# A change to a kernel

A Trainium2 kernel in raw Bass. Each change is traced through the code before it is run; then its result is given, and at the end why.

## The inputs

From the reference program:

~~~python
kernel_name = 'mk_seq_preln_d1_jaxref_r8_38cda3'
_drawn_inputs = setup_inputs
def setup_inputs(seed: int=0):
    np.random.seed(seed)
    _w = jnp.asarray
    def _L0_attn_setup():
        import jax, jax.numpy as jnp
        import numpy as np
        HEADS, D_MODEL, D_V = (16, 128, 64)
        D_K = D_MODEL // HEADS
        key = jax.random.key(seed)
        k1, k2, k3, k4, k5 = jax.random.split(key, 5)
        B, T = (2, 256)
        s = 1.0 / np.sqrt(D_MODEL)
        return {'x': jax.random.normal(k1, (B, T, D_MODEL), dtype=jnp.float32), 'Wq': jax.random.normal(k2, (D_MODEL, HEADS * D_K), dtype=jnp.float32) * s, 'Wk': jax.random.normal(k3, (D_MODEL, HEADS * D_K), dtype=jnp.float32) * s, 'Wv': jax.random.normal(k4, (D_MODEL, HEADS * D_V), dtype=jnp.float32) * s, 'Wo': jax.random.normal(k5, (HEADS * D_V, D_MODEL), dtype=jnp.float32) * (1.0 / np.sqrt(HEADS * D_V))}
    _L0_attn_in = _L0_attn_setup()
    def _L0_ffn_setup():
        import jax, jax.numpy as jnp
        import numpy as np
        NUM_EXPERTS = 8
        EXPERT_CAPACITY = 2.0
        key = jax.random.key(seed)
        k1, k2, k3, k4 = jax.random.split(key, 4)
        B, T, C, H, E = (4, 512, 128, 512, NUM_EXPERTS)
        x = jax.random.normal(k1, (B, T, C), jnp.float32)
        gate_w = jax.random.normal(k2, (C, E), jnp.float32) * 0.02
        w1 = jax.random.normal(k3, (E, C, H), jnp.float32) * 0.02
        w2 = jax.random.normal(k4, (E, H, C), jnp.float32) * 0.02
        return {'x': x, 'gate_w': gate_w, 'w1': w1, 'w2': w2}
    _L0_ffn_in = _L0_ffn_setup()
    _d = {'L0_attn_x': _L0_attn_in['x'], 'L0_attn_Wq': _L0_attn_in['Wq'], 'L0_attn_Wk': _L0_attn_in['Wk'], 'L0_attn_Wv': _L0_attn_in['Wv'], 'L0_attn_Wo': _L0_attn_in['Wo'], 'L0_ffn_gate_w': _L0_ffn_in['gate_w'], 'L0_ffn_w1': _L0_ffn_in['w1'], 'L0_ffn_w2': _L0_ffn_in['w2']}
    _x0 = _d['L0_attn_x']
    _d['L0_attn_x'] = jax.random.normal(jax.random.fold_in(jax.random.key(seed), 1), (16, 256, 128), dtype=_x0.dtype)
    del _x0
    return _d
def setup_inputs(seed=0):
    import zlib
    import numpy as np
    out = dict(_drawn_inputs(seed))
    spreads = {}
    factors = {'L0_ffn_gate_w': 5.358, 'L0_ffn_w1': 4.79, 'L0_ffn_w2': 4.711}
    for name, (base, spread) in spreads.items():
        noise = np.random.default_rng([zlib.crc32(name.encode()), seed]).standard_normal(out[name].shape)
        drawn = base * np.exp(spread * noise) if base else spread * noise
        out[name] = jnp.asarray(drawn.astype(out[name].dtype))
    for name, factor in factors.items():
        out[name] = (out[name] * factor).astype(out[name].dtype)
    return out
~~~

## The kernel

This version passes the check below. Parts that the changes do not touch are left out, as marked.

~~~python
import numpy as np
import concourse.bass as bass
from concourse import mybir
from contextlib import ExitStack
F32 = mybir.dt.float32
F32R = mybir.dt.float32r
BF16 = mybir.dt.bfloat16
U32 = mybir.dt.uint32
ALU = mybir.AluOpType
ACT = mybir.ActivationFunctionType
AX = mybir.AxisListType
P = 128
B, T, D = 16, 256, 128
TB = T // P
H, DK, DV = 16, 8, 64
HG = 4
G = H // HG
ROWS = P // HG
HALF = P // 2
UNITS = B * G
E, FF = 8, 512
CAP = 2 * T // E
HC = FF // P
EPS = 1e-5
MASKED = -1e30
RING = 2
EP = E // 2
QB = 4
LB = 2
LOADS = B // LB
LAST = B - QB
PASS = B // 2
STATIC = 10
GATHERED_AMID = {7: (8, 9)}
GATHERED_AFTER = {7: (10, 11)}
W1_UNIT = 62
TOP_UNITS = {**{u: (u - 45,) for u in range(45, 48)}, **{u: (2 * u - 93, 2 * u - 92) for u in range(48, 58)}}
TOPS_AHEAD = {4: range(6, 10), 5: range(15, 23)}
TOPS_BEHIND = {3: range(0, 6), 4: range(10, 15)}
LAST_PLACES_AT = 12
GATHERED_AT = {1: (5,), 2: (6,), 3: (7,), 8: (12,), 9: (13,), 10: (14,), 11: (15,)}
def has(index, n):
    return not isinstance(index, int) or 0 <= index < n
def await_count(engine, sem, count):
    if not isinstance(count, int) or count > 0:
        engine.wait_ge(sem, count)
def bcast(ap, axis, n):
    ap = ap.unsqueeze(axis)
    shape = list(ap.shape)
    shape[axis] = n
    return ap.broadcast_to(shape)
def f32(ap):
    return ap.bitcast(F32)
def block_kernel(nc, x, w_q, w_k, w_v, w_o, gate_w, w1, w2, out):
    x_tiles = x.rearrange("b (t p) d -> p (b t) d", p=P)
    out_tiles = out.rearrange("b (t p) d -> p (b t) d", p=P)
    with ExitStack() as ctx:
        def sb(name, shape, dt=F32, scope=ctx):
            return scope.enter_context(nc.sbuf_tensor(name, shape, dt))
        def ps(name, shape):
            return ctx.enter_context(nc.psum_tensor(name, shape, F32))
        def sem(name):
            return ctx.enter_context(nc.semaphore(name))
# ... lines 64 to 89 left out
        is_low = sb("is_low", [P, 2])
        hi_sign = sb("hi_sign", [P, 2])
# ... lines 92 to 102 left out
        with nc.sbuf_tensor("w1_raw", [P, E, FF], F32) as w1_raw:
# ... lines 104 to 106 left out
            def sa(name, shape, dt=F32):
                return sb(name, shape, dt, early)
# ... lines 109 to 149 left out
        q_rows = [nc.dram_tensor(f"q_rows{r}", [H, DK, 4, T], F32).ap() for r in range(RING)]
        k_rows = [nc.dram_tensor(f"k_rows{r}", [H, DK, 4, T], F32).ap() for r in range(RING)]
        tok_rows = nc.dram_tensor("tok_rows", [P, CAP], BF16).ap()
        s0_ps = ps("s0_ps", [P, HG, P])
        s1_ps = ps("s1_ps", [P, HG, T])
        t_ps = [ps(f"t_ps{r}", [P, 512]) for r in range(RING)]
        ctx_ps = ps("ctx_ps", [P, 2, T])
        misc_ps = [ps(f"misc_ps{r}", [P, 512]) for r in range(RING)]
# ... lines 158 to 163 left out
        last_halves = [to[:, 0:T].rearrange("p (a d) -> p a d", a=2) for to in (misc_ps[1], s1_ps[:, 0, :])]
        last_out_ps = [to.rearrange("p (t a d) -> p t a d", t=TB, a=2)
                       for to in (misc_ps[0][:, :], s0_ps[:, :, :].rearrange("p i q -> p (i q)"),
                                  t_ps[0][:, :], misc_ps[1][:, :])]
        last_place = [half for part in (xin_hi[0], xin_lo[0]) for half in
                      (part[:, 0:EP, :, :].rearrange("p e q s -> p e (q s)"),
                       part[:, EP:E, :, :].rearrange("p e q s -> p e (q s)"))]
        own_w_hi, own_w_lo = [k_diag[1][:, 0, k, :].rearrange("p (w c) -> p w c", w=2) for k in range(2)]
        own_hi = k_diag[1][:, 0, 2:4, :]
        own_ps = misc_ps[1][:, :].rearrange("p (w t) -> p w t", w=2)
        def w2_of(e):
            return w2_first[:, e, :, :] if e < EP else w2_rest[:, e - EP, :, :]
        def out_ps_of(b):
            return out_ps if b < LAST else last_out_ps[b - LAST]
        def place_of(b):
            return place[b % RING][:, :, :] if b < LAST else last_place[b - LAST]
        XPARTS = (0, 1, 4, 8, 12, 16)
        x_loaded = [sem(f"x_loaded{i}") for i in range(len(XPARTS) - 1)]
        wqk_loaded = sem("wqk_loaded")
# ... lines 183 to 186 left out
        zeroed = [sem(f"zeroed{r}") for r in range(RING)]
# ... lines 188 to 198 left out
        xT_ready = sem("xT_ready")
        qk_done = sem("qk_done")
        qk_hi_done = sem("qk_hi_done")
        qk_lo_done = sem("qk_lo_done")
        qk_stored = sem("qk_stored")
        zeroed_own = sem("zeroed_own")
        signs = sem("signs")
        own_w = sem("own_w")
        own_done = sem("own_done")
        own_hi_done = sem("own_hi_done")
        own_ready = sem("own_ready")
        qk_loaded = sem("qk_loaded")
        group_loaded = sem("group_loaded")
        v_done = sem("v_done")
        v_ready = sem("v_ready")
        s0_done = sem("s0_done")
        s1_done = sem("s1_done")
        max0 = sem("max0")
        max1 = sem("max1")
# ... lines 218 to 272 left out
        place_ready = sem("place_ready")
        out_done = sem("out_done")
        out_hi_added = sem("out_hi_added")
        out_ready = sem("out_ready")
        stored = sem("stored")
        QK_STORES = 16 * 4
        QK_LOADS = 16 * (1 + HG)
        Q_HI, Q_LO = (0, q_rows, slice(0, 2)), (0, q_rows, slice(2, 4))
        K_HI, K_LO = (1, k_rows, slice(0, 4, 2)), (1, k_rows, slice(1, 4, 2))
        def store_rows(engine, b, source, rows):
            w, to, copies = rows
            engine.dma_start(to[b % RING].rearrange("h d r t -> (h d) r t")[:, copies, :],
                             bcast(f32(source[:, w, :]), 1, 2)).then_inc(qk_stored, 16)
        def batches(engine, batch):
            for b in range(4):
                batch(b, b % 2)
            with engine.Fori(2, STATIC // 2) as pair:
                for k in range(2):
                    batch(pair * 2 + k, k)
            for b in range(STATIC, B):
                batch(b, b % 2)
        def at(u, units):
            return isinstance(u, int) and u in units
        block = ctx.enter_context(nc.Block())
        @block.sync
        def _(sp):
            def load_x(i):
                part = slice(XPARTS[i] * TB, XPARTS[i + 1] * TB)
                sp.dma_start(x_all[:, part, :], x_tiles[:, part, :]).then_inc(x_loaded[i], 16)
            def load_rows(b, groups, loaded, heads=range(HG)):
                sp.dma_start(f32(qT[b % RING][:, groups, :]),
                             q_rows[b % RING].rearrange("(j i) d r t -> (i d r) j t", j=G)[:, groups, :]).then_inc(loaded, 16)
                for i in heads:
                    sp.dma_start(f32(k_diag[b % RING][i * ROWS:(i + 1) * ROWS, groups, i, :]),
                                 k_rows[b % RING].rearrange("(j i) d r t -> i (d r) j t", j=G)[i][:, groups, :]).then_inc(loaded, 16)
            w2_parts = w2.rearrange("e (k p) c -> p e k c", p=P)
            load_x(0)
            sp.dma_start(wv_raw[:, :], w_v).then_inc(wv_loaded, 16)
            load_x(1)
            sp.dma_start(wo_sb[:, :, :], w_o.rearrange("(c p) n -> p c n", p=P)).then_inc(wo_loaded, 16)
            sp.dma_start(gate_sb[:, :], gate_w).then_inc(wo_loaded, 16)
            for b in range(B):
                sp.wait_ge(qk_hi_done, b + 1)
                await_count(sp, qk_loaded, QK_LOADS * (b - 1))
                if b in (2, 3):
                    sp.wait_ge(group_loaded, QK_LOADS * (b - 1))
                store_rows(sp, b, qk_hi, Q_HI)
                if b > 0:
                    store_rows(sp, b, qk_hi, K_HI)
                sp.wait_ge(qk_lo_done, b + 1)
                store_rows(sp, b, qk_lo, Q_LO)
                if b > 0:
                    store_rows(sp, b, qk_lo, K_LO)
                sp.wait_ge(qk_stored, QK_STORES * (b + 1))
                if b < RING:
                    sp.wait_ge(zeroed[b], 3 + b)
                await_count(sp, s1_done, G * (b - 1))
                if b == 0:
                    load_rows(b, slice(1, 2), group_loaded)
                    load_rows(b, slice(2, G), qk_loaded)
                elif b == 1:
                    load_rows(b, slice(0, 1), group_loaded)
                    load_rows(b, slice(1, G), qk_loaded)
                else:
                    load_rows(b, slice(0, G), qk_loaded)
                if b == 1:
                    for i in range(2, len(XPARTS) - 1):
                        load_x(i)
# ... lines 341 to 345 left out
            def store_toks(p):
                part = slice(p * HALF, (p + 1) * HALF)
                sp.wait_ge(row_ready[p], 1)
                sp.dma_start(tok_rows[part, :], tok_row[:, :]).then_inc(row_stored, 16)
                sp.wait_ge(row_stored, 16 * (p + 1))
            def load_toks(i):
                await_count(sp, pick_ready, (i - 1) * LB)
                if i < RING:
                    sp.wait_ge(qk_done, B)
                    sp.wait_ge(xT_done, B)
                    sp.wait_ge(wv_lo_done, 1)
                sp.dma_start(toks[i % RING][:, :, :],
                             bcast(rows[i * LB:(i + 1) * LB, :], 0, P)).then_inc(toks_loaded[i], 16)
            store_toks(0)
            load_toks(0)
# ... lines 361 to 378 left out
        def _(pool):
# ... lines 380 to 402 left out
            def half_products():
                lower, upper = slice(0, HALF), slice(HALF, P)
                for rows, a in ((lower, 0), (upper, 1)):
                    nc.gpsimd.tensor_copy(half_masks[rows, 0, :], causal_halves[rows, a, :])
                    nc.gpsimd.tensor_copy(half_masks[rows, 1, :], causal_halves[rows, a, :])
                nc.gpsimd.tensor_copy(half_rows[lower, 0, :], ident_bf[lower, :])
                nc.gpsimd.tensor_copy(half_rows[upper, 0, :], low_rows_of[upper, 0, :])
                nc.gpsimd.tensor_copy(half_rows[lower, 1, :], low_rows_of[lower, 1, :])
                nc.gpsimd.tensor_copy(half_rows[upper, 1, :], ident_bf[upper, :]).then_inc(halves, 1)
                pool.wait_ge(halves, 4)
                for at in (HALF - 1, P - 1):
                    nc.gpsimd.affine_select(out=half_masks[:, 1, :], in_=half_masks[:, 1, :], compare_op=ALU.not_equal,
                                            fill=MASKED, base=-at, pattern=[[0, HALF]], channel_multiplier=1).then_inc(halves, 1)
                    nc.gpsimd.affine_select(out=half_rows[:, 1, lower], in_=half_rows[:, 1, lower], compare_op=ALU.not_equal,
                                            fill=1.0, base=-at, pattern=[[0, HALF]], channel_multiplier=1).then_inc(halves, 1)
                    nc.gpsimd.affine_select(out=half_rows[:, 1, upper], in_=half_rows[:, 1, upper], compare_op=ALU.not_equal,
                                            fill=0.0, base=-at, pattern=[[0, HALF]], channel_multiplier=1).then_inc(halves, 1)
                    pool.wait_ge(halves, 7 if at < HALF else 10)
            def norm1_scale(b):
                pool.wait_ge(stats1, b + 1)
                nc.gpsimd.tensor_tensor(var1[:, :], mv1[:, :, 1], eps_sb[:, :], ALU.add).then_inc(var1_done, 1)
                pool.wait_ge(var1_done, b + 1)
                nc.gpsimd.tensor_tensor(rstd1[:, :], var1[:, :], neg_half[:, :], ALU.pow).then_inc(rstd1_done, 1)
            def norm_scale(b):
                pool.wait_ge(stats2, b + 1)
                nc.gpsimd.tensor_tensor(var2[:, :], mv2[:, :, 1], eps_sb[:, :], ALU.add).then_inc(var2_done, 1)
                pool.wait_ge(var2_done, b + 1)
                nc.gpsimd.tensor_tensor(rstd2[:, :], var2[:, :], neg_half[:, :], ALU.pow).then_inc(rstd2_done, 1)
            def split_w1(e):
                pool.wait_ge(w1_hi_done, e // 2 + 1)
                nc.gpsimd.tensor_tensor(w1_lo[:, e, :], w1_raw[:, e, :], f32(w1_hi[:, e, :]),
                                        ALU.subtract).then_inc(w1_ready, 1)
            def batch(b, par):
                for j in range(G):
                    u, r = b * G + j, j % RING
                    if j == 1 and has(b + 2, B):
                        norm1_scale(b + 2)
                    if j == 0 and has(b - 2, B):
                        norm_scale(b - 2)
                    if has(u, UNITS):
                        pool.wait_ge(inv0, u + 1)
                        await_count(pool, t_done, (u - 1) * 3)
                        nc.gpsimd.tensor_tensor(
                            probn[r][:, 0:HG * P].rearrange("p (i k) -> p i k", i=HG),
                            prob[r][:, 0:HG * P].rearrange("p (i k) -> p i k", i=HG),
                            bcast(inv[:, r, 0, :], 2, P), ALU.mult).then_inc(normed, 1)
                    if has(u, UNITS):
                        pool.wait_ge(inv1, u + 1)
                        nc.gpsimd.tensor_tensor(
                            probn[r][:, HG * P:].rearrange("p (i k) -> p i k", i=HG),
                            prob[r][:, HG * P:].rearrange("p (i k) -> p i k", i=HG),
                            bcast(inv[:, r, 1, :], 2, T), ALU.mult).then_inc(normed, 1)
            mask_shapes()
            norm1_scale(0)
            pool.wait_ge(rstd1_done, 1)
            half_products()
            norm1_scale(1)
            pool.wait_ge(w_hi, 3)
            nc.gpsimd.tensor_tensor(wv_lo[:, :], wv_raw[:, :], f32(wv_hi[:, :]), ALU.subtract).then_inc(wv_lo_done, 1)
            for j in range(2, G):
                nc.gpsimd.tensor_scalar(k_diag[1][:, j, :, :].rearrange("p i t -> p (i t)"),
                                        eps_sb[:, 0:1].broadcast_to([P, HG * T]), 0.0, None, ALU.mult).then_inc(zeroed[1], 1)
            nc.gpsimd.iota(tok_no[:, :], pattern=[[P, TB]], base=0, channel_multiplier=1,
                           allow_small_or_imprecise_dtypes=True).then_inc(numbered, 1)
            nc.gpsimd.iota(col_no[:, :], pattern=[[1, T]], base=0, channel_multiplier=0,
                           allow_small_or_imprecise_dtypes=True).then_inc(numbered, 1)
            batches(pool, batch)
            norm_scale(B - 2)
# ... lines 471 to 475 left out
            for m in range(B - 1):
                parts = y_parts[m // QB % RING]
                pool.wait_ge(y_hi_ready, m + 1)
                nc.gpsimd.tensor_tensor(parts[:, :, m % EP, 1, :], y_sb[m % RING][:, :, :],
                                        f32(parts[:, :, m % EP, 0, :]), ALU.subtract).then_inc(y_lo_ready, 1)
        @block.scalar
        def _(act):
# ... lines 483 to 485 left out
            for w in range(2):
                nc.scalar.activation(wqk_hi[:, w, :], wqk_raw[:, w, :], ACT.Copy,
                                     scale=(DK ** -0.5 if w == 0 else 1.0)).then_inc(w_hi, 1)
            def zero_keys(r, j, done):
                act.wait_ge(consts, 4)
                nc.scalar.activation(k_diag[r][:, j, :, :].rearrange("p i t -> p (i t)"),
                                     eps_sb[:, 0:1].broadcast_to([P, HG * T]), ACT.Copy, scale=0.0).then_inc(done, 1)
            def repeat_weights():
                act.wait_ge(w_hi, 2)
                for w in range(2):
                    nc.scalar.activation(own_w_hi[:, w, :].rearrange("p (i r d) -> p i r d", i=HG, r=4),
                                         bcast(f32(wqk_hi[:, w, 0:HG * DK]).rearrange("p (i d) -> p i d", i=HG), 2, 4),
                                         ACT.Copy).then_inc(own_w, 1)
            def split_norms(b, par, source=misc_ps[0]):
                act.wait_ge(xT_done, b + 1)
                nc.scalar.activation(xT_hi[par][:, :], source[:, 0:T], ACT.Copy).then_inc(xT_hi_done, 1)
            def split_qk(b):
                act.wait_ge(qk_done, b + 1)
                await_count(act, qk_stored, QK_STORES * b)
                nc.scalar.activation(qk_hi[:, :, :], misc_ps[0][:, :].rearrange("p (a t) -> p a t", a=2),
                                     ACT.Copy).then_inc(qk_hi_done, 1)
            def copy_values(w, q, vb, source=misc_ps[0]):
                act.wait_ge(v_done, w + 1)
                await_count(act, ctx_done, w - q - G)
                nc.scalar.activation(v_sb[vb][:, q % 2, (q // 2) * 512:(q // 2 + 1) * 512],
                                     source[:, :], ACT.Copy).then_inc(v_ready, 1)
            def exps(r, block_, scores, keys, first, done):
                for i in range(HG):
                    last = nc.scalar.activation(
                        prob[r][:, first + i * keys:first + (i + 1) * keys], scores[:, i, :], ACT.Exp,
                        bias=neg_max[:, r, block_, i:i + 1], accum_out=sums[:, r, block_, i:i + 1])
                last.then_inc(done, 1)
            def copy_turned(w, rm):
                act.wait_ge(t_done, w * 3 + 1)
                await_count(act, ctx_done, w - 1)
                nc.scalar.activation(probT[rm][:, 0:512], t_ps[rm][:, :], ACT.Copy).then_inc(t_act, 1)
            def copy_turned_late(w, rm):
                act.wait_ge(t_done, w * 3 + 2)
                nc.scalar.activation(probT[rm][:, 512:1024], t_ps[1 - rm][:, :], ACT.Copy).then_inc(t_act, 1)
            def copy_xg(b):
                act.wait_ge(xn2_ready, b + 1)
                nc.scalar.activation(xg_hi[:, bass.ds(b * TB, TB), :], xn2[:, :, :], ACT.Copy).then_inc(xg_hi_done, 1)
            def split_w1(ep):
                pair = slice(2 * ep, 2 * ep + 2)
                if ep == 0:
                    act.wait_ge(w1_loaded, 16)
                    act.wait_ge(s1_done, UNITS - G)
                    act.wait_ge(s0_done, UNITS - G)
                nc.scalar.activation(w1_hi[:, pair, :], w1_raw[:, pair, :], ACT.Copy).then_inc(w1_hi_done, 1)
            def weights(p):
                act.wait_ge(route[p], 2)
                nc.scalar.activation(shifted[:, :, :], shifted[:, :, :], ACT.Exp).then_inc(weight_done[p], 1)
            def copy_xin(b):
                act.wait_ge(pick_done, b + 1)
                if b == 0:
                    act.wait_ge(s1_done, UNITS)
                    act.wait_ge(s0_done, UNITS)
                await_count(act, h_done, (b // QB - 1) * 16)
                nc.scalar.activation(xin_hi[b // QB % RING][:, :, b % QB, :], pick_ps[b % RING],
                                     ACT.Copy).then_inc(xin_hi_ready, 1)
            def gelu(n, k):
                act.wait_ge(h_done, 4 * n + k + 1)
                nc.scalar.activation(hT[n % RING][:, k // 2, 2 * (k % 2):2 * (k % 2) + 2, :],
                                     h_ps[k % 2], ACT.Gelu).then_inc(h_ready, 1)
            def split_y(m):
                act.wait_ge(y_ready, m + 1)
                if m == 0:
                    act.wait_ge(ctx_done, UNITS)
                    act.wait_ge(t_done, 3 * UNITS)
                await_count(act, out_done, (m // QB - 1) * QB)
                nc.scalar.activation(y_parts[m // QB % RING][:, :, m % EP, 0, :], y_sb[m % RING][:, :, :],
                                     ACT.Copy).then_inc(y_hi_ready, 1)
            def batch(b, par):
                for j in range(G):
                    u = b * G + j
                    r1, r2, rm = (j + 1) % RING, j % RING, (j + 1) % RING
                    if has(u + 1, UNITS):
                        act.wait_ge(max0, u + 2)
                        await_count(act, normed, u * 2)
                        exps(r1, 0, s0_ps, P, 0, exp0)
                    if at(u, (1,)):
                        copy_values(1, 1, 0, misc_ps[1])
                    if j == 2 and has(b + 2, B):
                        split_norms(b + 2, par)
                    if j == 3 and has(b + 2, B):
                        split_qk(b + 2)
                    if has(u - 1, UNITS):
                        copy_turned(u - 1, rm)
                    if at(u, (63,)):
                        copy_xin(0)
                    if has(u + 1, UNITS):
                        act.wait_ge(max1, u + 2)
                        exps(r1, 1, s1_ps, T, HG * P, exp1)
                    if has(u - 1, UNITS):
                        copy_turned_late(u - 1, rm)
                    if at(u, (63,)):
                        copy_xin(1)
                    if at(u, (1,)):
                        copy_values(2, 2, 0)
                    if has(u + 2, UNITS) and not at(u, (0,)):
                        copy_values(u + 2, (j + 2) % G, par if j < 2 else 1 - par)
                    if j == 1 and has(b - 2, B):
                        copy_xg(b - 2)
                    if at(u, (41,)):
                        weights(0)
                    if at(u, (W1_UNIT,)):
                        split_w1(0)
            repeat_weights()
            split_norms(0, 0)
            zero_keys(0, 0, zeroed_own)
            act.wait_ge(wv_loaded, 16)
            nc.scalar.activation(wv_hi[:, :], wv_raw[:, :], ACT.Copy).then_inc(w_hi, 1)
            split_qk(0)
            act.wait_ge(qk_hi_done, 1)
            store_rows(act, 0, qk_hi, K_HI)
            act.wait_ge(qk_lo_done, 1)
            store_rows(act, 0, qk_lo, K_LO)
            zero_keys(0, 3, zeroed[0])
            act.wait_ge(own_ready, 1)
            zero_keys(1, 0, zeroed[1])
            split_norms(1, 1, misc_ps[1])
            act.wait_ge(max0, 1)
            exps(0, 0, s0_ps, P, 0, exp0)
            act.wait_ge(max1, 1)
            exps(0, 1, s1_ps, T, HG * P, exp1)
            split_qk(1)
            copy_values(0, 0, 0, misc_ps[1])
            batches(act, batch)
            copy_turned(63, 1)
            copy_xin(2)
            copy_turned_late(63, 1)
            split_w1(1)
            copy_xin(3)
            nc.scalar.activation(holds_gelu[:, :], eps_sb[:, 0:1], ACT.Gelu)
            copy_xg(B - 2)
            for n in range(B + 2):
# ... lines 622 to 624 left out
                if n < B:
                    if n == 0:
                        act.wait_ge(v_done, UNITS)
                    if n == 1:
                        act.wait_ge(wo_done, UNITS)
                        act.wait_ge(qk_stored, QK_STORES * B)
                    await_count(act, y_done, n - 1)
                    for k in range(4):
# ... lines 633 to 659 left out
        def _(dve):
            def norm_stats(src, bn, mv, bn_done, bn_count, stats_done):
                nc.vector.memset(holds_wait[:, :], 0.0)
                for tb in range(TB):
                    last = nc.vector.bn_stats(bn[:, tb, :], src(tb))
                last.then_inc(bn_done, 1)
                dve.wait_ge(bn_done, bn_count)
                nc.vector.memset(holds_wait[:, :], 0.0)
                for tb in range(TB):
                    last = nc.vector.bn_aggr(mv[:, tb, :], bn[:, tb, :])
                last.then_inc(stats_done, 1)
            def norm(dst, src, mv, rstd, done):
                for tb in range(TB):
                    last = nc.vector.tensor_scalar(dst[:, tb, :], src(tb), mv[:, tb, 0:1], rstd[:, tb:tb + 1],
                                                   ALU.subtract, ALU.mult)
                last.then_inc(done, 1)
            def split_qk_weights():
                dve.wait_ge(w_hi, 2)
                nc.vector.scalar_tensor_tensor(out=wqk_lo[:, 0, :], in0=wqk_raw[:, 0, :], scalar=DK ** -0.5,
                                               in1=f32(wqk_hi[:, 0, :]), op0=ALU.mult, op1=ALU.subtract).then_inc(w_lo, 1)
                nc.vector.tensor_tensor(wqk_lo[:, 1, :], wqk_raw[:, 1, :], f32(wqk_hi[:, 1, :]),
                                        ALU.subtract).then_inc(w_lo, 1)
            def sign_copies():
                dve.wait_ge(consts2, 1)
                for w, low in enumerate((ident[:, :].rearrange("p (a l c) -> p a l c", a=HG, l=2)[:, :, 1, :],
                                         ident[:, :].rearrange("p (a l c) -> p a l c", a=2 * HG, l=2)[:, :, 1, :])):
                    nc.vector.tensor_reduce(out=is_low[:, w:w + 1], in_=low, axis=AX.XY, op=ALU.add).then_inc(signs, 1)
                dve.wait_ge(signs, 2)
                nc.vector.tensor_scalar(hi_sign[:, :], is_low[:, :], -2.0, 1.0, ALU.mult, ALU.add).then_inc(signs, 1)
            def repeat_weights():
                dve.wait_ge(w_lo, 2)
                for w in range(2):
                    nc.vector.tensor_copy(own_w_lo[:, w, :].rearrange("p (i r d) -> p i r d", i=HG, r=4),
                                          bcast(wqk_lo[:, w, 0:HG * DK].rearrange("p (i d) -> p i d", i=HG), 2, 4)
                                          ).then_inc(own_w, 1)
            def split_own():
                dve.wait_ge(own_done, 1)
                dve.wait_ge(signs, 3)
                for w in range(2):
                    nc.vector.tensor_scalar(own_hi[:, w, :], own_ps[:, w, :], hi_sign[:, w:w + 1], None,
                                            ALU.mult).then_inc(own_hi_done, 1)
                dve.wait_ge(own_hi_done, 2)
                dve.wait_ge(zeroed_own, 1)
                nc.vector.scalar_tensor_tensor(out=qT[0][:, 0, :], in0=own_ps[:, 0, :], scalar=is_low[:, 0:1],
                                               in1=f32(own_hi[:, 0, :]), op0=ALU.mult, op1=ALU.add)
                for i in range(HG):
                    rows = slice(i * ROWS, (i + 1) * ROWS)
                    last = nc.vector.scalar_tensor_tensor(out=k_diag[0][rows, 0, i, :], in0=own_ps[rows, 1, :],
                                                          scalar=is_low[rows, 1:2], in1=f32(own_hi[rows, 1, :]),
                                                          op0=ALU.mult, op1=ALU.add)
                last.then_inc(own_ready, 1)
            def zero_keys(r, j):
                dve.wait_ge(consts, 4)
                nc.vector.tensor_scalar(k_diag[r][:, j, :, :].rearrange("p i t -> p (i t)"),
                                        eps_sb[:, 0:1].broadcast_to([P, HG * T]), 0.0, None, ALU.mult).then_inc(zeroed[r], 1)
            def norm1(b):
                dve.wait_ge(rstd1_done, b + 1)
                await_count(dve, xT_done, b)
                norm(xn1, lambda tb: x_all[:, b * TB + tb, :], mv1, rstd1, xn1_ready)
            def split_norms(b, par, source=misc_ps[0]):
                dve.wait_ge(xT_hi_done, b + 1)
                nc.vector.tensor_tensor(xT_lo[par][:, :], source[:, 0:T], f32(xT_hi[par][:, :]),
                                        ALU.subtract).then_inc(xT_ready, 1)
            def split_qk(b):
                dve.wait_ge(qk_hi_done, b + 1)
                nc.vector.tensor_tensor(qk_lo[:, :, :], misc_ps[0][:, :].rearrange("p (a t) -> p a t", a=2),
                                        f32(qk_hi[:, :, :]), ALU.subtract).then_inc(qk_lo_done, 1)
            def add_x(b):
                tiles = bass.ds(b * TB, TB)
                dve.wait_ge(wo_done, (b + 1) * G)
                nc.vector.tensor_tensor(x_all[:, tiles, :], misc_ps[1][:, 0:T].rearrange("p (t d) -> p t d", t=TB),
                                        x_all[:, tiles, :], ALU.add).then_inc(x1_ready, 1)
            def norm2_stats(b):
                dve.wait_ge(x1_ready, b + 1)
                await_count(dve, rstd2_done, b)
                norm_stats(lambda tb: x_all[:, b * TB + tb, :], bn6b, mv2, bn2_done, b + 1, stats2)
            def norm2(b):
                dve.wait_ge(rstd2_done, b + 1)
                await_count(dve, x2T_done, b)
                await_count(dve, xg_lo_done, b)
                norm(xn2, lambda tb: x_all[:, b * TB + tb, :], mv2, rstd2, xn2_ready)
            def copy_gate(b, source):
                dve.wait_ge(gate_done, b + 1)
                nc.vector.tensor_copy(gate_logit[:, bass.ds(b * TB, TB), :],
                                      source[:, 0:TB * E].rearrange("p (t e) -> p t e", t=TB)).then_inc(gate_ready, 1)
            def copy_x2T(b, source):
                dve.wait_ge(x2T_done, b + 1)
                await_count(dve, gate_done, b)
                nc.vector.tensor_copy(xn2T[:, :], source[:, 0:T]).then_inc(x2T_ready, 1)
            def split_xg(b):
                dve.wait_ge(xg_hi_done, b + 1)
                tiles = bass.ds(b * TB, TB)
                nc.vector.tensor_tensor(xg_lo[:, tiles, :], xn2[:, :, :], f32(xg_hi[:, tiles, :]),
                                        ALU.subtract).then_inc(xg_lo_done, 1)
            def copy_context(w, r):
                dve.wait_ge(ctx_done, w + 1)
                await_count(dve, wo_done, w - 1)
                nc.vector.tensor_copy(ctxT[r][:, :, :], ctx_ps[:, :, :]).then_inc(ctx_ready, 1)
            def copy_turned(w, rm):
                dve.wait_ge(t_done, w * 3 + 3)
                await_count(dve, ctx_done, w - 1)
                nc.vector.tensor_copy(probT[rm][:, 1024:1536], t_ps[rm][:, :]).then_inc(t_dve, 1)
            def shift_logits(p):
                logits = gate_logit[:, p * PASS * TB:(p + 1) * PASS * TB, :]
                dve.wait_ge(gate_ready, (p + 1) * PASS)
                nc.vector.tensor_reduce(out=neg_top[:, :], in_=logits, axis=AX.X, op=ALU.max,
                                        negate=True).then_inc(route[p], 1)
                dve.wait_ge(route[p], 1)
                nc.vector.tensor_tensor(shifted[:, :, :], logits, bcast(neg_top[:, :], 2, E),
                                        ALU.add).then_inc(route[p], 1)
# ... lines 770 to 782 left out
            def copy_probs(p, source):
                dve.wait_ge(probsT_done[p], 1)
                nc.vector.tensor_copy(left[:, :], source).then_inc(rounds[p], 1)
# ... lines 786 to 797 left out
            def tops(p):
                dve.wait_ge(found[p], CAP // 8)
                at_ = top_at[:, :, :].rearrange("p k s -> p (k s)")
                if p == 1:
                    dve.wait_ge(row_stored, 16)
                    dve.wait_ge(twiceT_done[0], 1)
                nc.vector.tensor_copy(tok_row[:, :], at_).then_inc(row_ready[p], 1)
                nc.vector.tensor_copy(tok_twice[:, :, :], bcast(at_, 1, 2)).then_inc(twice_ready[p], 1)
                nc.vector.tensor_copy(prob_twice[:, :, :],
                                      bcast(top8[:, :, :].rearrange("p k s -> p (k s)"), 1, 2)).then_inc(twice_ready[p], 1)
            def slots(p):
                dve.wait_ge(twiceT_done[p], 1)
                for to, at_ in ((slot_tok, T), (slot_prob, T + HALF)):
                    by_pair = side_ps[:, at_:at_ + HALF].rearrange("p (b ep h) -> p h ep b", b=PASS, h=2)
                    for half in range(2):
                        rows = slice(half * CAP, (half + 1) * CAP)
                        nc.vector.tensor_copy(to[rows, :, p * PASS:(p + 1) * PASS],
                                              by_pair[rows, half, :, :]).then_inc(slots_ready[p], 1)
# ... lines 816 to 826 left out
            def split_xin(b):
                dve.wait_ge(xin_hi_ready, b + 1)
                if b == QB:
                    dve.wait_ge(normed, 2 * UNITS)
                await_count(dve, h_done, (b // QB - 1) * 16)
                nc.vector.tensor_tensor(xin_lo[b // QB % RING][:, :, b % QB, :], pick_ps[b % RING],
                                        f32(xin_hi[b // QB % RING][:, :, b % QB, :]), ALU.subtract).then_inc(xin_lo_ready, 1)
            def take_gathered(b):
                if b + 1 not in (PASS, PASS + 3, PASS + 4) and b + 1 < B:
                    picks(b + 1)
                split_xin(b)
# ... lines 838 to 849 left out
            def add_out(b):
                tiles = slice(b * TB, (b + 1) * TB)
                dve.wait_ge(out_done, b + 1)
                nc.vector.tensor_tensor(x_all[:, tiles, :], out_ps_of(b)[:, :, 0, :], x_all[:, tiles, :],
                                        ALU.add).then_inc(out_hi_added, 1)
                dve.wait_ge(out_hi_added, b + 1)
                nc.vector.tensor_tensor(x_all[:, tiles, :], out_ps_of(b)[:, :, 1, :], x_all[:, tiles, :],
                                        ALU.add).then_inc(out_ready, 1)
            def scale_y(m):
                dve.wait_ge(slots_ready[m // QB * QB // PASS], 4)
                dve.wait_ge(y_done, m + 1)
                if m == 0:
                    dve.wait_ge(normed, 2 * UNITS)
                await_count(dve, y_lo_ready, m - 1)
                chances = slot_prob[:, m % EP, m // QB * QB:(m // QB + 1) * QB]
                nc.vector.tensor_tensor(y_sb[m % RING][:, :, :], y_ps, bcast(chances, 2, D), ALU.mult).then_inc(y_ready, 1)
# ... lines 866 to 875 left out
            def add_last_half(tb):
                tile = x_all[:, (B - 1) * TB + tb, :]
                dve.wait_ge(last_half_done, tb + 1)
                nc.vector.tensor_tensor(tile, last_halves[tb][:, 0, :], tile, ALU.add).then_inc(last_half_added, 1)
                dve.wait_ge(last_half_added, tb + 1)
                nc.vector.tensor_tensor(tile, last_halves[tb][:, 1, :], tile, ALU.add).then_inc(last_half_ready, 1)
# ... lines 882 to 1050 left out
        @block.tensor
        def _(pe):
            pe.wait_ge(consts2, 3)
            def split_product(out_, w_h, w_l, x_h, x_l):
                nc.tensor.matmul(out_, w_h, x_h, start=True, stop=False)
                nc.tensor.matmul(out_, w_h, x_l, start=False, stop=False)
                return nc.tensor.matmul(out_, w_l, x_h, start=False, stop=True)
            def own_queries_keys():
                pe.wait_ge(own_w, 4)
                for w in range(2):
                    last = split_product(own_ps[:, w, :], own_w_hi[:, w, :], own_w_lo[:, w, :],
                                         xT_hi[0][:, :], xT_lo[0][:, :])
                last.then_inc(own_done, 1)
            def turn_first_norms(b, to=misc_ps[0]):
                pe.wait_ge(xn1_ready, b + 1)
                for tb in range(TB):
                    last = nc.tensor.transpose(to[:, tb * P:(tb + 1) * P], xn1[:, tb, :], ident[:, :])
                last.then_inc(xT_done, 1)
            def queries_keys(xb):
                for w in range(2):
                    last = split_product(misc_ps[0][:, w * T:(w + 1) * T], wqk_hi[:, w, :], wqk_lo[:, w, :],
                                         xT_hi[xb][:, :], xT_lo[xb][:, :])
                last.then_inc(qk_done, 1)
            def values(q, xb, to=misc_ps[0]):
                toks = slice((q % 2) * P, (q % 2 + 1) * P)
                cols = slice((q // 2) * 512, (q // 2 + 1) * 512)
                split_product(to[:, :], xT_hi[xb][:, toks], xT_lo[xb][:, toks],
                              wv_hi[:, cols], wv_lo[:, cols]).then_inc(v_done, 1)
            def first_scores(q, kb):
                nc.tensor.matmul(s0_ps[:, :, :], qT[kb][:, q, 0:P], k_diag[kb][:, q, :, 0:P], start=False, stop=True,
                                 skip_group_check=True).then_inc(s0_done, 1)
# ... lines 1082 to 1104 left out
            def turn_last(w, rm):
                pe.wait_ge(t_act, w * 2 + 1)
                q1 = probn[rm][:, HG * P:].rearrange("p (i k) -> p i k", i=HG)
                t = t_ps[rm][:, :].rearrange("p (i q) -> p i q", i=HG)
                for i in range(HG):
                    last = nc.tensor.transpose(t[:, i, :], q1[:, i, P:T], ident[:, :])
                last.then_inc(t_done, 1)
# ... lines 1112 to 1128 left out
            def project(w, g, r):
                for tb in range(TB):
                    for c in range(2):
                        last = nc.tensor.matmul(misc_ps[1][:, tb * D:(tb + 1) * D], ctxT[r][:, c, tb * P:(tb + 1) * P],
                                                wo_sb[:, 2 * g + c, :], start=(g == 0 and tb == 0 and c == 0),
                                                stop=(g == G - 1 and c == 1), skip_group_check=True)
                last.then_inc(wo_done, 1)
            def gate(b, to):
                for tb in range(TB):
                    last = nc.tensor.matmul(to[:, tb * E:(tb + 1) * E], xn2T[:, tb * P:(tb + 1) * P],
                                            gate_sb[:, :], start=True, stop=True)
                last.then_inc(gate_done, 1)
            def turn_norms(b, to):
                for tb in range(TB):
                    last = nc.tensor.transpose(to[:, tb * P:(tb + 1) * P], xn2[:, tb, :], ident[:, :])
                last.then_inc(x2T_done, 1)
            def turn_probs(p, to):
                pe.wait_ge(route[p], 5)
                for tb in range(TB):
                    last = nc.tensor.transpose(to[:, tb * P:(tb + 1) * P], probs[:, tb, :, :].rearrange("p b e -> p (b e)"),
                                               ident[:, :])
                last.then_inc(probsT_done[p], 1)
            def turn_tops(p):
                pe.wait_ge(twice_ready[p], 2)
                nc.tensor.transpose(side_ps[:, T:T + HALF], tok_twice[:, :, :].rearrange("p h s -> p (h s)"), ident[0:HALF, 0:HALF])
                nc.tensor.transpose(side_ps[:, T + HALF:T + P], prob_twice[:, :, :].rearrange("p h s -> p (h s)"),
                                    ident[0:HALF, 0:HALF]).then_inc(twiceT_done[p], 1)
# ... lines 1156 to 1200 left out
            def out_product(b, pairs):
                for tb in range(TB):
                    for ep in pairs:
                        last = nc.tensor.matmul(out_ps_of(b)[:, tb, :, :], place_of(b)[:, ep, tb * P:(tb + 1) * P],
                                                y_parts[b // QB % RING][:, b % QB, ep, :, :],
                                                start=(ep == 0 and (b < LAST or tb == 0)), stop=(ep == EP - 1),
                                                skip_group_check=b >= LAST)
                return last
            def batch(b, par):
                for j in range(G):
# ... lines 1211 to 1265 left out
                    if has(u + 2, UNITS):
                        w, q = u + 2, (j + 2) % G
                        xb = par if j < 2 else 1 - par
                        if at(u, (0,)):
                            pe.wait_ge(qk_lo_done, 2)
                        else:
                            await_count(pe, v_ready, w)
                        if at(u, (44,)):
                            pe.wait_ge(rounds[0], 1)
                        if j == 0:
                            await_count(pe, gate_ready, b - 2 if has(b - 3, B) else 0)
                        if j == 1:
                            await_count(pe, x2T_ready, b - 1 if has(b - 2, B) else 0)
                        if j == 2 and has(b + 2, B):
                            pe.wait_ge(xT_ready, b + 3)
                        if j == 3 and has(b + 2, B):
                            pe.wait_ge(qk_lo_done, b + 3)
                        values(q, xb)
            turn_first_norms(0)
            pe.wait_ge(w_hi, 2)
            pe.wait_ge(w_lo, 2)
            pe.wait_ge(xT_ready, 1)
            queries_keys(0)
            own_queries_keys()
            nc.tensor.matmul(s0_ps[:, :, :], ident_bf[:, :], bcast(causal[:, :], 1, HG), start=True, stop=True)
            pe.wait_ge(own_ready, 1)
            first_scores(0, 0)
            turn_first_norms(1, misc_ps[1])
            pe.wait_ge(halves, 10)
            second_scores(0, 0)
            pe.wait_ge(xT_ready, 2)
            pe.wait_ge(qk_lo_done, 1)
            queries_keys(1)
            pe.wait_ge(w_hi, 3)
            pe.wait_ge(wv_lo_done, 1)
            values(0, 0, misc_ps[1])
            pe.wait_ge(group_loaded, QK_LOADS)
            pe.wait_ge(filled0, 1)
            first_scores(1, 0)
# ... lines 1305 to 1385 left out
INPUTS = ["L0_attn_x", "L0_attn_Wq", "L0_attn_Wk", "L0_attn_Wv", "L0_attn_Wo",
          "L0_ffn_gate_w", "L0_ffn_w1", "L0_ffn_w2"]
def kernel(**inputs):
# ... lines 1389 to 1392 left out
    for name in INPUTS:
        a = np.ascontiguousarray(inputs[name])
        arrays[f"in_{name}"] = a
        aps.append(nc.dram_tensor(f"in_{name}", a.shape, mybir.dt.from_np(a.dtype), kind="ExternalInput").ap())
    result = nc.dram_tensor("out_0", [B, T, D], F32, kind="ExternalOutput").ap()
# ... lines 1398 to 1401 left out
~~~

## The check

Each version is built for the chip and then run in the instruction-level simulator with its race detector on. The run must end, and the outputs must be finite and agree with the reference within bounds. A version can fail by a data race, a semaphore race, a deadlock, NaN or inf, wrong values, a read of memory that it has not written, or a refusal by the build. The simulator fills memory that was never written with NaN and refuses most reads of bytes that still belong to an earlier tile.

## Change 1, to the kernel above

~~~diff
--- before.py
+++ after.py
@@ -170,7 +170,7 @@
                        part[:, EP:E, :, :].rearrange("p e q s -> p e (q s)"))]
         own_w_hi, own_w_lo = [k_diag[1][:, 0, k, :].rearrange("p (w c) -> p w c", w=2) for k in range(2)]
         own_hi = k_diag[1][:, 0, 2:4, :]
-        own_ps = misc_ps[1][:, :].rearrange("p (w t) -> p w t", w=2)
+        own_ps = [misc_ps[1][:, 0:T], t_ps[0][:, 0:T]]
         def w2_of(e):
             return w2_first[:, e, :, :] if e < EP else w2_rest[:, e - EP, :, :]
         def out_ps_of(b):
@@ -205,7 +205,11 @@
         signs = sem("signs")
         own_w = sem("own_w")
         own_done = sem("own_done")
-        own_hi_done = sem("own_hi_done")
+        own_q_hi_done = sem("own_q_hi_done")
+        own_k_hi_done = sem("own_k_hi_done")
+        own_k_done = sem("own_k_done")
+        own_keys_ready = sem("own_keys_ready")
+        group_stored = sem("group_stored")
         own_ready = sem("own_ready")
         qk_loaded = sem("qk_loaded")
         group_loaded = sem("group_loaded")
@@ -279,10 +283,11 @@
         QK_LOADS = 16 * (1 + HG)
         Q_HI, Q_LO = (0, q_rows, slice(0, 2)), (0, q_rows, slice(2, 4))
         K_HI, K_LO = (1, k_rows, slice(0, 4, 2)), (1, k_rows, slice(1, 4, 2))
-        def store_rows(engine, b, source, rows):
+        def store_rows(engine, b, source, rows, heads=slice(0, H), done=qk_stored):
             w, to, copies = rows
-            engine.dma_start(to[b % RING].rearrange("h d r t -> (h d) r t")[:, copies, :],
-                             bcast(f32(source[:, w, :]), 1, 2)).then_inc(qk_stored, 16)
+            part = slice(heads.start * DK, heads.stop * DK)
+            engine.dma_start(to[b % RING].rearrange("h d r t -> (h d) r t")[part, copies, :],
+                             bcast(f32(source[part, w, :]), 1, 2)).then_inc(done, 16)
         def batches(engine, batch):
             for b in range(4):
                 batch(b, b % 2)
@@ -316,19 +321,27 @@
                 await_count(sp, qk_loaded, QK_LOADS * (b - 1))
                 if b in (2, 3):
                     sp.wait_ge(group_loaded, QK_LOADS * (b - 1))
-                store_rows(sp, b, qk_hi, Q_HI)
-                if b > 0:
+                if b == 0:
+                    group, rest = slice(HG, 2 * HG), slice(2 * HG, H)
+                    store_rows(sp, b, qk_hi, K_HI, group, group_stored)
+                    sp.wait_ge(qk_lo_done, b + 1)
+                    store_rows(sp, b, qk_lo, K_LO, group, group_stored)
+                    for source, rows in ((qk_hi, Q_HI), (qk_hi, K_HI), (qk_lo, Q_LO), (qk_lo, K_LO)):
+                        store_rows(sp, b, source, rows, rest)
+                    sp.wait_ge(group_stored, QK_STORES)
+                    sp.wait_ge(zeroed[b], 1)
+                    load_rows(b, slice(1, 2), group_loaded)
+                else:
+                    store_rows(sp, b, qk_hi, Q_HI)
                     store_rows(sp, b, qk_hi, K_HI)
-                sp.wait_ge(qk_lo_done, b + 1)
-                store_rows(sp, b, qk_lo, Q_LO)
-                if b > 0:
+                    sp.wait_ge(qk_lo_done, b + 1)
+                    store_rows(sp, b, qk_lo, Q_LO)
                     store_rows(sp, b, qk_lo, K_LO)
                 sp.wait_ge(qk_stored, QK_STORES * (b + 1))
                 if b < RING:
                     sp.wait_ge(zeroed[b], 3 + b)
                 await_count(sp, s1_done, G * (b - 1))
                 if b == 0:
-                    load_rows(b, slice(1, 2), group_loaded)
                     load_rows(b, slice(2, G), qk_loaded)
                 elif b == 1:
                     load_rows(b, slice(0, 1), group_loaded)
@@ -458,6 +471,7 @@
             half_products()
             norm1_scale(1)
             pool.wait_ge(w_hi, 3)
+            pool.wait_ge(own_ready, 1)
             nc.gpsimd.tensor_tensor(wv_lo[:, :], wv_raw[:, :], f32(wv_hi[:, :]), ALU.subtract).then_inc(wv_lo_done, 1)
             for j in range(2, G):
                 nc.gpsimd.tensor_scalar(k_diag[1][:, j, :, :].rearrange("p i t -> p (i t)"),
@@ -496,6 +510,16 @@
                     nc.scalar.activation(own_w_hi[:, w, :].rearrange("p (i r d) -> p i r d", i=HG, r=4),
                                          bcast(f32(wqk_hi[:, w, 0:HG * DK]).rearrange("p (i d) -> p i d", i=HG), 2, 4),
                                          ACT.Copy).then_inc(own_w, 1)
+            def split_own_keys():
+                act.wait_ge(own_done, 1)
+                act.wait_ge(signs, 3)
+                nc.scalar.activation(own_hi[:, 1, :], own_ps[1], ACT.Copy, scale=hi_sign[:, 1:2]).then_inc(own_k_hi_done, 1)
+            def own_keys():
+                act.wait_ge(own_k_done, 1)
+                for i in range(2, HG):
+                    rows = slice(i * ROWS, (i + 1) * ROWS)
+                    last = nc.scalar.activation(k_diag[0][rows, 0, i, :], f32(own_hi[rows, 1, :]), ACT.Copy)
+                last.then_inc(own_keys_ready, 1)
             def split_norms(b, par, source=misc_ps[0]):
                 act.wait_ge(xT_done, b + 1)
                 nc.scalar.activation(xT_hi[par][:, :], source[:, 0:T], ACT.Copy).then_inc(xT_hi_done, 1)
@@ -597,10 +621,13 @@
             nc.scalar.activation(wv_hi[:, :], wv_raw[:, :], ACT.Copy).then_inc(w_hi, 1)
             split_qk(0)
             act.wait_ge(qk_hi_done, 1)
-            store_rows(act, 0, qk_hi, K_HI)
+            store_rows(act, 0, qk_hi, Q_HI, slice(HG, 2 * HG), group_stored)
+            split_own_keys()
             act.wait_ge(qk_lo_done, 1)
-            store_rows(act, 0, qk_lo, K_LO)
+            store_rows(act, 0, qk_lo, Q_LO, slice(HG, 2 * HG), group_stored)
+            own_keys()
             zero_keys(0, 3, zeroed[0])
+            act.wait_ge(own_keys_ready, 1)
             act.wait_ge(own_ready, 1)
             zero_keys(1, 0, zeroed[1])
             split_norms(1, 1, misc_ps[1])
@@ -693,20 +720,20 @@
                                           bcast(wqk_lo[:, w, 0:HG * DK].rearrange("p (i d) -> p i d", i=HG), 2, 4)
                                           ).then_inc(own_w, 1)
             def split_own():
-                dve.wait_ge(own_done, 1)
+                dve.wait_ge(own_done, 2)
                 dve.wait_ge(signs, 3)
-                for w in range(2):
-                    nc.vector.tensor_scalar(own_hi[:, w, :], own_ps[:, w, :], hi_sign[:, w:w + 1], None,
-                                            ALU.mult).then_inc(own_hi_done, 1)
-                dve.wait_ge(own_hi_done, 2)
+                nc.vector.tensor_scalar(own_hi[:, 0, :], own_ps[0], hi_sign[:, 0:1], None, ALU.mult).then_inc(own_q_hi_done, 1)
+                dve.wait_ge(own_k_hi_done, 1)
+                nc.vector.scalar_tensor_tensor(out=own_hi[:, 1, :], in0=own_ps[1], scalar=is_low[:, 1:2],
+                                               in1=f32(own_hi[:, 1, :]), op0=ALU.mult, op1=ALU.add).then_inc(own_k_done, 1)
+                dve.wait_ge(own_q_hi_done, 1)
+                nc.vector.scalar_tensor_tensor(out=qT[0][:, 0, :], in0=own_ps[0], scalar=is_low[:, 0:1],
+                                               in1=f32(own_hi[:, 0, :]), op0=ALU.mult, op1=ALU.add)
+                dve.wait_ge(own_k_done, 1)
                 dve.wait_ge(zeroed_own, 1)
-                nc.vector.scalar_tensor_tensor(out=qT[0][:, 0, :], in0=own_ps[:, 0, :], scalar=is_low[:, 0:1],
-                                               in1=f32(own_hi[:, 0, :]), op0=ALU.mult, op1=ALU.add)
-                for i in range(HG):
+                for i in range(2):
                     rows = slice(i * ROWS, (i + 1) * ROWS)
-                    last = nc.vector.scalar_tensor_tensor(out=k_diag[0][rows, 0, i, :], in0=own_ps[rows, 1, :],
-                                                          scalar=is_low[rows, 1:2], in1=f32(own_hi[rows, 1, :]),
-                                                          op0=ALU.mult, op1=ALU.add)
+                    last = nc.vector.tensor_copy(k_diag[0][rows, 0, i, :], f32(own_hi[rows, 1, :]))
                 last.then_inc(own_ready, 1)
             def zero_keys(r, j):
                 dve.wait_ge(consts, 4)
@@ -1057,10 +1084,9 @@
                 return nc.tensor.matmul(out_, w_l, x_h, start=False, stop=True)
             def own_queries_keys():
                 pe.wait_ge(own_w, 4)
-                for w in range(2):
-                    last = split_product(own_ps[:, w, :], own_w_hi[:, w, :], own_w_lo[:, w, :],
-                                         xT_hi[0][:, :], xT_lo[0][:, :])
-                last.then_inc(own_done, 1)
+                for w in (1, 0):
+                    split_product(own_ps[w], own_w_hi[:, w, :], own_w_lo[:, w, :],
+                                  xT_hi[0][:, :], xT_lo[0][:, :]).then_inc(own_done, 1)
             def turn_first_norms(b, to=misc_ps[0]):
                 pe.wait_ge(xn1_ready, b + 1)
                 for tb in range(TB):
@@ -1289,6 +1315,7 @@
             own_queries_keys()
             nc.tensor.matmul(s0_ps[:, :, :], ident_bf[:, :], bcast(causal[:, :], 1, HG), start=True, stop=True)
             pe.wait_ge(own_ready, 1)
+            pe.wait_ge(own_keys_ready, 1)
             first_scores(0, 0)
             turn_first_norms(1, misc_ps[1])
             pe.wait_ge(halves, 10)
~~~

### Trace

1. The hunks, in order.
 - `own_ps` becomes a list: `misc_ps[1][:, 0:T]` and `t_ps[0][:, 0:T]`, so two banks.
 - `own_hi_done` is replaced by `own_q_hi_done`, `own_k_hi_done`, `own_k_done`, `own_keys_ready` and `group_stored`.
 - `store_rows` gains `heads` and `done`, and slices both partitions and DRAM rows.
 - The sync loop at b = 0 stores group 1 first under `group_stored`, then heads 8 to 15 under `qk_stored`. It then waits and loads group 1 early.
 - The Pool engine gains a wait on `own_ready`.
 - ScalarE gains `split_own_keys` and `own_keys`. Its two DMAs now store Q rows of heads 4 to 7 under `group_stored`.
 - VectorE `split_own` shares the key work with ScalarE.
 - TensorE does w = 1 first with one increment per product, and waits on `own_keys_ready` as well.

2. Shapes of the new stores. `heads=slice(4, 8)` gives part 32:64, and `slice(8, 16)` gives 64:128. Heads 0 to 3 of batch 0 are no longer stored. The loads of batch 0 take groups `slice(1, 2)` and `slice(2, G)`, heads 4 to 7 and 8 to 15 under `"(j i) d r t"`. Group 0 is built on chip, so no unwritten DRAM row is read.

3. Counts. `group_stored` receives K_HI and K_LO from sync and Q_HI and Q_LO from ScalarE: 4 × 16 = 64 = `QK_STORES`. `qk_stored` receives four stores of the rest at b = 0, 64 again, so `QK_STORES * (b + 1)` still fits for every later b. Each wait is for the full sum, so an early part-completion cannot meet it.

4. Own products. PE writes `own_ps[1]` in t_ps[0], then `own_ps[0]` in misc_ps[1]. ScalarE waits `own_done` 1 and reads t_ps[0] while PE may write misc_ps[1]: different banks. VectorE waits `own_done` 2. Does VectorE read t_ps[0] together with ScalarE? `dve.wait_ge(own_k_hi_done, 1)` stands before its read of `own_ps[1]`, and its earlier read is of misc_ps[1]. No collision there.

5. Values. `own_hi[:, 1, :]` becomes ps × sign, then ps × is_low + that. A high row gives the rounded value, a low row ps minus it, the same as the old formula. The in-place update has the same elements in and out. Rows 0 to 63 are copied by VectorE after `own_k_done`, and rows 64 to 127 by ScalarE, each start partition a multiple of 32. The ScalarE write is issued after its `zero_keys(0, 0, zeroed_own)`, and ScalarE's own wait on `own_k_done` is transitively later than `own_k_hi_done`, an increment by a ScalarE instruction after the zeroing. The per-partition scale operand is a form that the Trainium skill's "ScalarE: Activation LUTs" allows.

6. Reuse of k_diag[1] group 0. `zero_keys(1, 0, zeroed[1])` overwrites own_hi and the repeated weights. It stands after waits on `own_keys_ready` and `own_ready`. PE's reads of the weights ended before `own_done` 2, on which VectorE waited. Both readers are covered.

7. Deadlock? `own_ready` needs `own_k_hi_done`, which ScalarE gives before its wait on `qk_lo_done`. So whichever of split_own and split_qk(0) VectorE runs first, ScalarE does not block it. The Pool wait on `own_ready` delays `wv_lo`, which PE wants only after `queries_keys(1)`. The masks and constants come earlier on Pool. No cycle appears in the printed lines.

8. `sp.wait_ge(zeroed[b], 1)` with b = 0 is meant for the zeroing of group 1. `zeroed[0]` is also incremented by ScalarE's `zero_keys(0, 3, zeroed[0])`. Can that one satisfy the wait first? It follows `own_keys`, which waits on VectorE's `own_k_done`. Where the zeroings of groups 1 and 2 stand on VectorE is in left-out lines. If they precede split_own, group 1 is zeroed first. This stays open and the verdict does not rest on it.

9. Who protects the sources of the split stores? ScalarE issues `store_rows(act, 0, qk_hi, Q_HI, slice(HG, 2 * HG), group_stored)`, a DMA that reads qk_hi[32:64, 0, :]. The next writer of qk_hi is `split_qk(1)` on the same engine. Its waits are `act.wait_ge(qk_done, b + 1)`, so 2, and `await_count(act, qk_stored, QK_STORES * b)`, so 64.
 Before the change, all the batch-0 stores (sync Q_HI and Q_LO, ScalarE K_HI and K_LO) counted in `qk_stored`, and 64 meant that all had ended. Now 64 comes from the four stores of heads 8 to 15 alone. The four group-1 stores count in `group_stored`, on which only sync waits.

10. Is there another path from `group_stored` to `split_qk(1)`? Sync issues the four rest stores before `sp.wait_ge(group_stored, QK_STORES)`, so their increments carry nothing of it. `qk_done` 2 comes from `queries_keys(1)`, after waits on halves, `xT_ready` 2 and `qk_lo_done` 1. PE's wait on `group_loaded`, which would carry it, comes after `queries_keys(1)` and `values(0, 0, ...)`. ScalarE's other waits in between are `own_done` 1, `signs` 3, `qk_lo_done` 1, `own_k_done` 1, `consts` 4, `own_keys_ready`, `own_ready`, `xT_done` 2, `max0` 1 and `max1` 1. The last two concern unit 0, whose scores precede the group load. The softmax body is left out, but unit 0 uses only on-chip group 0 data, and `group_stored` is a new name with no other wait in the diff.

11. Does queue order help? For the sync DMAs, the group stores were issued before the rest on the same queue. The Trainium skill's "DMA: Bandwidth & Descriptors" says completion is not FIFO per issuing engine and that the ordering to rely on is the completion semaphore. For ScalarE's two stores not even a shared queue exists with the ones counted in `qk_stored`. Issuing a DMA on ScalarE's stream does not hold a later activation until the DMA has read its source.

12. The same does not hold for qk_lo. VectorE's `split_qk(1)` itself waits only on `qk_hi_done` 2 before writing qk_lo, while the Q_LO and K_LO group stores read qk_lo[32:64]. But ahead of it VectorE waits on `s0_done` 2, an increment of `first_scores(1, 0)`, which follows PE's wait on `group_loaded` and through it sync's wait on `group_stored` 64, so that write comes after them. So ScalarE's Q_HI group read of batch 0, for which not even a shared queue exists, has no order against batch 1's write of qk_hi. At b = 1 and later every store counts in `qk_stored`, so the gap is once only.

13. Weighing. The missing order in steps 9 to 12 is in the dependency graph on every schedule, even if the DMA normally ends microseconds earlier. A race detector that follows semaphores should report qk_hi written by ScalarE against the DMA's read. The values would probably come out right in time, so the race is the expected first failure. The `zeroed[0]` wait of step 8 is second, only possible. The forecast is a data race.

Verdict before the run: it fails with a data race (chance of passing: 14 in 100).

### Result

The version failed with a data race.

~~~text
RaceCondition: Single-core race (core 0)
WRITE(qk_hi) without proper synchronization with prior op READ(qk_hi) that updates group_stored to 32, but this WRITE only waited on group_stored >= 16. The prior op is SDMA packets on HWDGE queue of Activation (qActDynamicHW) engines 0,1,2,3,4,5,6,7,8,9,10,11,12,13,14,15 (#2 on engine 0).
Prior Instruction I-878 : ACT DMACopy wait:S[qk_hi_done]>=1 out=[dt.float32@q_rows0_set+32768:[[1024, 32], [256, 2], [1, 256]]] in=[dt.float32@qk_hi_set+16384:[[512, 32], [0, 2], [1, 256]]] queue=qActDynamicHW mode=Copy oob_is_err=True cce_op=AluOpType.bypass single_packet=False ant_dge_precooked=True  update:S[group_stored]+=16
Current Instruction I-907 : ACT Activation wait:S[qk_stored]>=64 out=[dt.float32r@qk_hi_set:[[512, 128], [1, 512]]] in=[dt.float32@misc_ps0_set:[[512, 128], [1, 512]], 0, 1, 0] func=ActivationFunctionType.Copy  update:S[qk_hi_done]++1
~~~

## Trying a fix

Steps 9 to 12 found this. I-878 is ScalarE's Q_HI group store reading `qk_hi`, which takes `group_stored` to 32. I-907 is `split_qk(1)`: it waits for `qk_stored` 64, while its inherited order reaches only `group_stored` 16. It needs all 64, which also orders `qk_lo` through `qk_hi_done`.

~~~diff
--- before.py
+++ after.py
@@ -527,4 +527,6 @@
                 act.wait_ge(qk_done, b + 1)
                 await_count(act, qk_stored, QK_STORES * b)
+                if at(b, (1,)):
+                    act.wait_ge(group_stored, QK_STORES)
                 nc.scalar.activation(qk_hi[:, :, :], misc_ps[0][:, :].rearrange("p (a t) -> p a t", a=2),
                                      ACT.Copy).then_inc(qk_hi_done, 1)
~~~

Count 64 is the full total of the four group stores, so the write of `qk_hi` follows every read, and VectorE's `qk_lo` write follows through `qk_hi_done` 2. All four stores are issued without needing `split_qk(1)`, so no deadlock should arise. The remaining risk is `sp.wait_ge(zeroed[b], 1)`, whose safety rests on left-out VectorE order; likely the zeroing of group 1 precedes `split_own`. A pass is expected. Chance of passing: 81 in 100.

The patched version passed the check.

The pass confirms that ScalarE's wait for the full `group_stored` count orders batch 1's write of `qk_hi`; the `qk_lo` half was not tested alone, and the patched version was not run on a chip. The patch cures the fault and keeps the split stores and the early load. It gives up only the freedom of `split_qk(1)` to start before the group stores end. The forecast's order of VectorE's zeroing was a guess at left-out lines.

## Why change 1 failed

The rule is in the code and in the Trainium skill's "DMA: Bandwidth & Descriptors": DMA completion is not FIFO per issuing engine, and only the full completion count shows that a DMA has ended. Before the change all batch-0 stores counted in `qk_stored`, so ScalarE's one wait protected both sources. On a chip the order is equally missing, so batch 1's values could enter batch 0's rows (not run on a chip).

The trace in hindsight. Steps 9 to 11 decided it, and their main point holds: the full `group_stored` count does not reach ScalarE's write. Steps 10 and 11 go too far in finding no order at all: the message grants the write 16 of `group_stored`, though it does not name the path. Within one ring a later packet's write comes after an earlier packet's read. Sync's group stores and its rest stores share a queue and each spread over all 16 engines, so the `qk_stored` increments of the rest stores come after the reads of sync's group stores. Step 11 passes over this; the one unordered read is that of ScalarE's Q_HI store, which is in other rings. Step 8 rested on left-out lines; the patched version keeps that `zeroed[b]` wait, and its pass clears it for the checker only. Step 10 relied in part on the left-out softmax body; the message bears it out for the read of `qk_hi`.

To carry over. When some DMAs are moved to a new semaphore, list every wait on the old one that protected their buffers, and check that the next writer of each source is still ordered after the reads: by a wait for the new semaphore's full count, its own or one that it inherits, or by later DMAs in all the same rings whose completion it waits for.
